# A change to a kernel

A Trainium2 kernel in raw Bass. Each change is traced through the code before it is run; then its result is given, and at the end why.

## The inputs

From the reference program:

~~~python
kernel_name = 'mk_decoder_postln_d2_seqx_r8_c4d401'
~~~

The reference program's inputs, by name, type and shape:

~~~text
x: float32 [16, 128, 128]
ctx_1024: float32 [16, 128, 128]
L0_attn_past_states: float32 [2, 1, 256, 128]
L0_attn_Wq: float32 [128, 128]
L0_attn_bq: float32 [128]
L0_attn_Wk: float32 [128, 128]
L0_attn_bk: float32 [128]
L0_attn_Wv: float32 [128, 128]
L0_attn_bv: float32 [128]
L0_attn_Wo: float32 [128, 128]
L0_attn_bo: float32 [128]
L0_attn_Wrq: float32 [128, 128]
L0_attn_brq: float32 [128]
L0_attn_Wrk: float32 [128, 128]
L0_attn_brk: float32 [128]
L0_attn_Wrv: float32 [128, 128]
L0_attn_brv: float32 [128]
L0_attn_Wg: float32 [256, 128]
L0_attn_bg: float32 [128]
L0_xattn_Wq: float32 [128, 128]
L0_xattn_bq: float32 [128]
L0_xattn_Wk: float32 [128, 128]
L0_xattn_bk: float32 [128]
L0_xattn_Wv: float32 [128, 128]
L0_xattn_bv: float32 [128]
L0_xattn_Wo: float32 [128, 128]
L0_xattn_bo: float32 [128]
L0_ffn_centroids: float32 [16, 128]
L0_ffn_expert_biases: float32 [16]
L0_ffn_Wr: float32 [16, 128, 128]
L0_ffn_br: float32 [16, 128]
L0_ffn_Ws: float32 [2, 128, 128]
L0_ffn_bs: float32 [2, 128]
L1_attn_g: float32 [1]
L1_attn_uv_w: float32 [640, 128]
L1_attn_gamma: float32 [2, 128]
L1_attn_beta: float32 [2, 128]
L1_attn_w_rel: float32 [255]
L1_attn_o_w: float32 [128, 256]
L1_attn_res_scale: float32 [128]
L1_xattn_Wq: float32 [128, 128]
L1_xattn_Wk: float32 [128, 128]
L1_xattn_Wv: float32 [128, 128]
L1_ffn_Wg: float32 [8, 128]
L1_ffn_ln_scale: float32 [8, 128]
L1_ffn_ln_bias: float32 [8, 128]
L1_ffn_W1: float32 [8, 128, 32]
L1_ffn_b1: float32 [8, 32]
L1_ffn_W2: float32 [8, 32, 128]
L1_ffn_b2: float32 [8, 128]
~~~

## The kernel

This version passes the check below. Parts that the changes do not touch are left out, as marked.

~~~python
from contextlib import ExitStack
import numpy as np
import concourse.bass as bass
from concourse import mybir
F32 = mybir.dt.float32
BF16 = mybir.dt.bfloat16
ALU = mybir.AluOpType
ACT = mybir.ActivationFunctionType
AX_X = mybir.AxisListType.X
P = 128
B = 16
NH, HD = 16, 8
# ... lines 13 to 68 left out
    def after(self, name, count):
        return self[name], self.counted[name] + count
class Chip:
    pass
def declare(nc, ctx):
# ... lines 74 to 151 left out
    c.QT = c.shared[:, 0:n_q].bitcast(BF16).rearrange("p (g j t) -> p g j t", g=2, j=NJ)
# ... lines 153 to 165 left out
    c.left = sb("left", [P, 3, 4 * P])
    c.qk_parts = sb("qk_parts", [P, 2, 3, 4 * P], BF16)
    c.warm = sb("warm", [P, 2])
    c.negmax = sb("negmax", [P, 2, NH], BF16)
    c.neg_T = sb("neg_T", [NH, 2, P], BF16)
# ... lines 171 to 181 left out
    c.gate = sb("gate", [P, PAIR])
# ... lines 183 to 187 left out
    c.route = sb("route", [P, 7, 4, NE])
# ... lines 189 to 237 left out
    s.own("load_", "first turn past out rest rows")
# ... lines 239 to 241 left out
    s.own("cross_", "x_norm keep x_turned x_t out_prod out stats")
# ... lines 243 to 247 left out
    each = ("x0=32 x1=16 x2=16 qt0=192 qt1=192 kt0=192 kt1=192 v_proj v maxprod*2 max*2 max_turned neg negd0=128 "
            "negd1=128 score*2 exp*2 pv*2 ctx o_turned recip norm ctx_turned ctx_t")
    s.share([("self_", each), ("cross_", each)])
    for which in ("q_", "k_"):
        s.share([(ph + which, "proj=4 hi=4 rest=4 mid=4 lo=4") for ph in ("self_", "cross_")])
# ... lines 253 to 260 left out
    s.share([
        ("rec_", "ctx_sum=32 maxprod=256 neg=32 max_turned=32 exp=128 score=256 ctx=32 pv=128 ctx_t=8 max=256 recip=32 norm=32 y=8 "
                 "o_turned=32 stats=8 ctx_turned=8 none=0 gate_prod=8 tanh=8 diff=8 mixed=8 "
                 "qt0 qt1 negd0 negd1 negd2 negd3 gate mix out_turned"),
# ... lines 265 to 268 left out
        ("top_", "never=0 x_turned=8 x_t=8 hidden=8 gelu=8 logits_prod=8 xs=16 turned=8 none=0 choice=40 mask_t=8 masked=8 out=8 "
                 "rows=8 nothing=0 out_prod=8"),
# ... lines 271 to 282 left out
def rest(c, dve, name, g, bias, parts, left):
# ... lines 284 to 287 left out
    nc.vector.scalar_tensor_tensor(left, split_bank(c, name, g), bias, parts[:, 0, :], ALU.add, ALU.subtract)\
        .then_inc(s[name + "rest"], 1)
def middle_act(c, act, name, g, parts, left):
    nc, s = c.nc, c.sem
    act.wait_ge(*s.after(name + "rest", g + 1))
    nc.scalar.copy(parts[:, 1, :], left).then_inc(s[name + "mid"], 1)
def low_dve(c, dve, name, g, parts, left):
    nc, s = c.nc, c.sem
    dve.wait_ge(*s.after(name + "mid", g + 1))
    nc.vector.tensor_tensor(parts[:, 2, :], left, parts[:, 1, :], ALU.subtract).then_inc(s[name + "lo"], 1)
def middle_low_pool(c, pool, name, g, parts, left):
    s = c.sem
    pool.wait_ge(*s.after(name + "rest", g + 1))
    pool.tensor_copy(parts[:, 1, :], left).then_inc(s[name + "mid"], 1)
    pool.wait_ge(*s.after(name + "mid", g + 1))
    pool.tensor_tensor(parts[:, 2, :], left, parts[:, 1, :], ALU.subtract).then_inc(s[name + "lo"], 1)
# ... lines 304 to 310 left out
def group_of(i):
    return i // 4, (i // 4) % 2, (i % 4) * P
LAST = B + 4
def attention_pe(c, pe, ph, more=None, lead=None):
    nc, s = c.nc, c.sem
    cross = ph == "cross_"
    x_T, kv_T = (c.xq_T, c.xk_T) if cross else (c.xk_T, c.xk_T)
# ... lines 318 to 321 left out
    def project_q(g, *waits):
        if not cross:
# ... lines 324 to 328 left out
    def project_k(g, *waits):
        pe.wait_ge(*s.after(ph + "x%d" % (g % 3), 16 * (g // 3 + 1)))
        project(ph + "k_", g, (c.w_xqk if cross else c.w_qk)[:, 1, :], c.xk_T[:, g % 3, :], *waits)
    def project_v(i):
        g, _, at_ = group_of(i)
# ... lines 334 to 339 left out
        nc.tensor.matmul(c.v_cols, c.xk_T[:, g % 3, at_:at_ + P], c.w_xv[:, :] if cross else c.w_v[:, :],
# ... lines 341 to 348 left out
    def max_scores(i, half):
        g, gp, at_ = group_of(i)
        if half == 0 and i % 4 == 0:
            pe.wait_ge(*s.after(ph + "qt%d" % gp, 96 * (g // 2 + 1)))
            pe.wait_ge(*s.after(ph + "kt%d" % gp, 96 * (g // 2 + 1)))
        if half or i:
            pe.wait_ge(*s.after(ph + "max", 2 * i + half))
        for a in range(4):
            for r in range(2):
                j = 4 * half + a
                last = nc.tensor.matmul(c.max_banks[r][:, a * P:(a + 1) * P], c.QT[64 * r:64 * r + 62, gp, j, at_:at_ + P],
                                        c.KT[64 * r:64 * r + 62, gp, j, at_:at_ + P], start=True, stop=True)
        last.then_inc(s[ph + "maxprod"], 1)
    def turn_max(i):
# ... lines 363 to 365 left out
        elif i:
            pe.wait_ge(*s.after(ph + "neg", i))
        nc.tensor.transpose(c.neg_cols[0:NH, :], c.negmax[:, i % 2, :], c.ident_b[:, :]).then_inc(s[ph + "max_turned"], 1)
    def scores(i, half):
        g, gp, at_ = group_of(i)
        if half == 0:
            pe.wait_ge(*s.after(ph + "negd%d" % (i % 2), 16 * (i // 2 + 1)))
            if i == 0 and not cross:
# ... lines 374 to 376 left out
        for a in range(4):
            for r in range(2):
                j = 4 * half + a
                last = nc.tensor.matmul(c.score_banks[r][:, a * P:(a + 1) * P], c.KT[64 * r:64 * r + 64, gp, j, at_:at_ + P],
                                        c.QT[64 * r:64 * r + 64, gp, j, at_:at_ + P], start=True, stop=True)
        last.then_inc(s[ph + "score"], 1)
    def values(i, half):
        pe.wait_ge(*s.after(ph + "exp", 2 * i + half + 1))
        if half == 0:
# ... lines 386 to 388 left out
            elif not cross:
# ... lines 390 to 407 left out
    def turn_norm(i):
        pe.wait_ge(*s.after(ph + "norm", i + 1))
        if cross and i:
            pe.wait_ge(*s.after("cross_out", i))
        elif i + 3 <= B:
            pe.wait_ge(*s.after(ph + "neg", i + 3))
# ... lines 414 to 424 left out
    def cross_out(i):
        pe.wait_ge(*s.after("cross_ctx_t", i + 1))
        pe.wait_ge(*s.after("cross_neg", min(i + 4, B)))
        g, gp, at_ = group_of(i)
        nc.tensor.matmul(c.out_cols, c.ctx_T[:, gp, at_:at_ + P], c.w_xo[:, :], start=True, stop=True)\
# ... lines 430 to 438 left out
    def window(t):
        if cross:
# ... lines 441 to 471 left out
    if cross:
# ... lines 473 to 481 left out
    for t in range(LAST + (1 if cross else 0)):
# ... lines 483 to 490 left out
        if cross and 0 <= t - 4 < B:
# ... lines 492 to 502 left out
            project_v(t)
        window(t)
        if 0 <= t - 2 < B:
            values(t - 2, 1)
        if t < B:
            turn_max(t)
        elif lead:
            lead(t, 2)
        if more:
            more(t)
def attention_act(c, act, ph, more=None):
    nc, s = c.nc, c.sem
    cross = ph == "cross_"
    bias = c.b_xqk if cross else c.b_qk
    def high_of(name, which, g):
        if g:
            act.wait_ge(*s.after(ph + "%st%d" % (name, (g - 1) % 2), 96 * ((g - 1) // 2 + 1)))
        high(c, act, ph + name + "_", g, bias[:, which:which + 1], c.qk_parts[:, which])
    def exp(i, half):
        act.wait_ge(*s.after(ph + "score", 2 * i + half + 1))
        if i >= 2:
            act.wait_ge(*s.after(ph + "pv", 2 * i + half - 3))
        nc.scalar.activation(c.probs[:, (2 * i + half) % 4, :], c.score_pairs[0], ACT.Exp, scale=HEAD_SCALE)\
            .then_inc(s[ph + "exp"], 1)
    def copy_ctx(i):
        act.wait_ge(*s.after(ph + "pv", 2 * i + 2))
        if i >= 2:
            act.wait_ge(*s.after(ph + "o_turned", i - 1))
        nc.scalar.copy(c.o_T[:, i % 2, :], c.ctx_bank).then_inc(s[ph + "ctx"], 1)
    def copy_norm(i):
        g, gp, at_ = group_of(i)
        act.wait_ge(*s.after(ph + "ctx_turned", i + 1))
        if not cross and g >= 2 and i % 4 == 0:
            act.wait_ge(*s.after("self_out_proj", g - 1))
        if cross and i >= 8:
            act.wait_ge(*s.after("cross_out_prod", i - 7))
        nc.scalar.copy(c.ctx_T[:, gp, at_:at_ + P], c.norm_cols).then_inc(s[ph + "ctx_t"], 1)
    def copy_neg(i):
        act.wait_ge(*s.after(ph + "max_turned", i + 1))
# ... lines 542 to 551 stand in the diff
            .then_inc(s["self_out"], 1)
    def high_rq(g):
        if g == 3:
            act.wait_ge(*s.after("past_kt", 96))
        high(c, act, "rq_", g, c.b_rq[:, 0:1], c.rq_parts[:, g])
    def copy_x(g):
        act.wait_ge(*s.after("cross_x_turned", g + 1))
        if g >= 2:
            act.wait_ge(*s.after("cross_q_proj", g - 1))
        nc.scalar.copy(c.xq_T[:, g % 2, :], c.proj_bank).then_inc(s["cross_x_t"], 1)
    def window(t):
        if cross:
            if t % 4 == 0 and t < 12:
                high_of("q", 0, t // 4 + 1)
            if t % 4 == 1 and t < 12:
                high_of("k", 1, t // 4 + 1)
            if t % 4 == 3 and t < 8:
                copy_x(t // 4 + 2)
            return
        if t % 4 == 0 and t < 12:
            high_of("q", 0, t // 4 + 1)
        if t % 4 == 1 and t < 12:
            high_of("k", 1, t // 4 + 1)
        if t == 6:
            high(c, act, "past_", 0, c.b_rk[:, 0:1], c.rq_parts[:, 3])
        if t in (10, 14, 16, 19):
            high_rq({10: 0, 14: 1, 16: 2, 19: 3}[t])
        if t in (7, 11, 15, 18):
            copy_out({7: 0, 11: 1, 15: 2, 18: 3}[t])
    if cross:
        high_of("k", 1, 0)
        middle_act(c, act, "cross_k_", 0, c.qk_parts[:, 1], c.left[:, 1, :])
        copy_x(0)
        high_of("q", 0, 0)
        middle_act(c, act, "cross_q_", 0, c.qk_parts[:, 0], c.left[:, 0, :])
        copy_x(1)
    else:
        act.wait_ge(*s.after("load_first", c.n_load_first * 16))
        high_of("q", 0, 0)
        middle_act(c, act, "self_q_", 0, c.qk_parts[:, 0], c.left[:, 0, :])
        high_of("k", 1, 0)
        middle_act(c, act, "self_k_", 0, c.qk_parts[:, 1], c.left[:, 1, :])
        act.wait_ge(*s.after("set_zero", 2))
        spread_rows(c, act, "self_k_", 0, c.KT[:, 0], c.qk_parts[:, 1], K_ORDER, "self_kt0")
    for t in range(LAST + 1):
        if 0 <= t - 2 < B:
# ... lines 598 to 604 stand in the diff
            exp(t - 2, 1)
        if 0 <= t - 3 < B:
            copy_norm(t - 3)
        if 0 <= t - 2 < B:
            copy_ctx(t - 2)
        if more:
            more(t)
def attention_dve(c, dve, ph, more=None, lead=None):
    nc, s = c.nc, c.sem
    cross = ph == "cross_"
    bias = c.b_xqk if cross else c.b_qk
    b_v = c.b_xv if cross else c.b_v
    def rest_of(name, which, g):
        rest(c, dve, ph + name + "_", g, bias[:, which:which + 1], c.qk_parts[:, which], c.left[:, which, :])
    def rest_rq(g):
        if g == 0:
            dve.wait_ge(*s.after("past_lo", 1))
        rest(c, dve, "rq_", g, c.b_rq[:, 0:1], c.rq_parts[:, g], c.left[:, 2, :])
    def add_v_bias(i):
        dve.wait_ge(*s.after(ph + "v_proj", i + 1))
        if i >= 4:
            dve.wait_ge(*s.after(ph + "pv", 2 * i - 6))
        nc.vector.tensor_tensor(c.V[:, i % 4, :, 0:HD], c.v_cols.rearrange("p (h d) -> p h d", h=NH),
                                b_v[:, :].rearrange("p (h d) -> p h d", h=NH), ALU.add).then_inc(s[ph + "v"], 1)
    def halves():
        dve.wait_ge(*s.after("load_past", c.n_load_past * 16))
        nc.vector.tensor_scalar(c.b_rv_half[:, :], c.b_rv[:, :], 0.5, None, ALU.mult).then_inc(s["set_bias"], 1)
        nc.vector.tensor_scalar(c.b_g_half[:, :], c.b_g[:, :], 0.5, None, ALU.mult).then_inc(s["set_bias"], 1)
    def past_v():
        dve.wait_ge(*s.after("past_v_proj", 1))
        dve.wait_ge(*s.after("set_bias", 2))
        for t in range(4):
            last = nc.vector.scalar_tensor_tensor(
                c.rV[:, t, :, 0:HD], c.proj_bank[:, t * P:(t + 1) * P].rearrange("p (h d) -> p h d", h=NH), 0.5,
                c.b_rv_half[:, :].rearrange("p (h d) -> p h d", h=NH), ALU.mult, ALU.add)
        last.then_inc(s["past_v"], 1)
    def maximum(i, half):
        dve.wait_ge(*s.after(ph + "maxprod", 2 * i + half + 1))
        if half == 0 and i >= 2:
# ... lines 644 to 647 left out
    def normalise(i):
        dve.wait_ge(*s.after(ph + "o_turned", i + 1))
        turned = c.misc.rearrange("p (h v) -> p h v", h=NH)
        nc.vector.reciprocal(c.recip[:, i % 2, :], turned[:, :, HD]).then_inc(s[ph + "recip"], 1)
        dve.wait_ge(*s.after(ph + "recip", i + 1))
        if i >= 2:
            dve.wait_ge(*s.after(ph + "ctx_turned", i - 1))
        nc.vector.scalar_tensor_tensor(c.ctx[:, i % 2, :].rearrange("p (h d) -> p h d", h=NH), turned[:, :, 0:HD],
                                       2.0 if cross else 1.0,
                                       c.recip[:, i % 2, :].unsqueeze(2).broadcast_to([P, NH, HD]), ALU.mult, ALU.mult)\
            .then_inc(s[ph + "norm"], 1)
# ... lines 659 to 672 left out
    def window(t):
# ... lines 674 to 677 left out
        if cross:
# ... lines 679 to 681 left out
        if t == 6:
            rest(c, dve, "past_", 0, c.b_rk[:, 0:1], c.rq_parts[:, 3], c.left[:, 2, :])
# ... lines 684 to 686 left out
            prepare_dve(c, dve)
        if t in (10, 14, 16, 19):
            rest_rq({10: 0, 14: 1, 16: 2, 19: 3}[t])
    if cross:
        rest_of("k", 1, 0)
        dve.wait_ge(*s.after("ln1_rstd", 1))
        for i in range(4):
            norm_x(i)
        low_dve(c, dve, "cross_k_", 0, c.qk_parts[:, 1], c.left[:, 1, :])
        rest_of("q", 0, 0)
        for i in range(4, 8):
            norm_x(i)
        low_dve(c, dve, "cross_q_", 0, c.qk_parts[:, 0], c.left[:, 0, :])
    else:
        rest_of("q", 0, 0)
        low_dve(c, dve, "self_q_", 0, c.qk_parts[:, 0], c.left[:, 0, :])
        rest_of("k", 1, 0)
        low_dve(c, dve, "self_k_", 0, c.qk_parts[:, 1], c.left[:, 1, :])
    for t in range(LAST + 1):
        if t < B:
            maximum(t, 0)
        elif lead:
            lead(t, 0)
        if cross and 0 <= t - 4 < B:
            add_out(t - 4)
        if 0 <= t - 3 < B:
            normalise(t - 3)
        if t:
            window(t - 1)
        if t < B:
            maximum(t, 1)
            add_v_bias(t)
        elif lead:
            lead(t, 1)
        if cross and t + 8 < B:
            norm_x(t + 8)
        if cross and 0 <= t - 4 < B:
            statistics(t - 4)
        if lead and t >= B:
            lead(t, 2)
        if more:
            more(t)
def attention_pool(c, pool, ph):
    s = c.sem
    cross = ph == "cross_"
    def residual(i):
# ... lines 733 to 754 stand in the diff
    cross = ph == "cross_"
    def load(g):
        if g >= 3:
            sp.wait_ge(*s.after(ph + "v_proj", 4 * (g - 3) + 4))
            sp.wait_ge(*s.after(ph + "k_proj", g - 2))
        sp.dma_start(c.xk_T[:, g % 3, :].rearrange("p (b t) -> p b t", b=4),
                     x_T[4 * g:4 * g + 4].rearrange("b p t -> p b t")).then_inc(s[ph + "x%d" % (g % 3)], 16)
    def queries(g):
        if g >= 2:
            sp.wait_ge(*s.after(ph + "score", 8 * (g - 1)))
        elif cross:
            sp.wait_ge(*s.after("rec_score", 4 * STEPS * (g + 3)))
        spread_rows(c, sp, ph + "q_", g, c.QT[:, g % 2], c.qk_parts[:, 0], Q_ORDER, ph + "qt%d" % (g % 2))
    def keys(g):
        if g >= 2:
            sp.wait_ge(*s.after(ph + "score", 8 * (g - 1)))
        elif cross:
            sp.wait_ge(*s.after("self_score", 2 * B))
        spread_rows(c, sp, ph + "k_", g, c.KT[:, g % 2], c.qk_parts[:, 1], K_ORDER, ph + "kt%d" % (g % 2))
    load(0)
    if cross:
        load(1)
        load(2)
        keys(0)
        queries(0)
    else:
        others("first")
        load(1)
        sp.wait_ge(*s.after("set_zero", 2))
        queries(0)
        others("rows")
    for t in range(B + 2):
        if t % 4 == 2 and t < 12:
            queries(t // 4 + 1)
        if t % 4 == 3 and t < 12:
            keys(t // 4 + 1)
        if others:
            others(t)
        if t == 0 and not cross:
            load(2)
        if t == 4:
            load(3)
        if t == 14 and not cross:
            past_queries_sp(c, sp, 0)
        if not cross and t == 8:
# ... lines 800 to 802 left out
ALL_STEPS = NPAIR * STEPS
def max_place(m):
    return m // STEPS, (m % STEPS) // 2, m % 2
class PastPE:
# ... lines 807 to 810 left out
    def max_scores(self, m, r):
# ... lines 812 to 822 left out
        self.nc.tensor.matmul(c.max_banks[r], c.QT[64 * r:64 * r + 62, g % 2, j, off:off + P],
# ... lines 824 to 843 left out
    def scores(self, n, k, r, more):
# ... lines 845 to 859 left out
        for a in range(2):
            last = self.nc.tensor.matmul(c.score_pairs[i % 2][:, r * 512 + a * PAIR:r * 512 + (a + 1) * PAIR],
                                         c.rKT[64 * r:64 * r + 64, 2 * g + a, t * P:(t + 1) * P],
                                         c.QT[64 * r:64 * r + 64, (n // 2) % 2, 2 * g + a,
                                              (n % 2) * PAIR:(n % 2 + 1) * PAIR], start=True, stop=True)
            if a == 0 and more:
# ... lines 866 to 914 left out
    def run(self):
        self.lead(LEAD - self.ahead)
        self.turn_max(0, 0)
        for n in range(NPAIR):
            for k in range(STEPS):
                i = STEPS * n + k
                more = self.ahead < ALL_STEPS
                self.scores(n, k, 1, more)
                if i >= 2:
                    self.values((i - 2) // STEPS, (i - 2) % STEPS)
                self.scores(n, k, 0, more)
                self.ahead += more
                if i == 0:
                    self.turn_max(0, 1)
                if k == 2 and n:
                    self.turn_ctx(n - 1, 3)
                if k in (3, 7):
                    self.turn_max(n, k // 4 + 2)
                if k == 5 and n:
                    self.turn_sum(n - 1)
                if k in (6, 10, 14):
                    self.turn_ctx(n, k // 4 - 1)
                if k == 9 and n:
                    self.gate_product(n - 1)
                if k in (11, 15) and n + 1 < NPAIR:
                    self.turn_max(n + 1, k // 4 - 2)
                if k == 13 and n:
                    self.turn_out(n - 1)
        n = NPAIR - 1
        self.values(n, STEPS - 2)
        self.values(n, STEPS - 1)
        self.turn_ctx(n, 3)
        self.turn_sum(n)
        self.gate_product(n)
        self.turn_out(n)
def past_attention_act(c, act):
# ... lines 951 to 974 left out
    def tanh(n):
# ... lines 976 to 982 left out
        nc.scalar.activation(c.gate[:, :], c.gate_t[:, :], ACT.Copy, bias=0.5, scale=0.5).then_inc(s["rec_gate"], 1)
# ... lines 984 to 1006 left out
class PastDVE:
# ... lines 1008 to 1028 left out
    def normalise(self, n, g):
        c, dve, nc, s = self.c, self.dve, self.nc, self.s
        dve.wait_ge(*s.after("rec_o_turned", n * 4 + (g + 1)))
        turned = c.misc.rearrange("p (q v) -> p q v", v=HV)
        nc.vector.reciprocal(c.recip[:, 0, :], turned[:, :, HD]).then_inc(s["rec_recip"], 1)
        dve.wait_ge(*s.after("rec_recip", n * 4 + (g + 1)))
        if g > 0 or n:
            dve.wait_ge(*s.after("rec_ctx_sum", n * 4 + g))
        nc.vector.tensor_tensor(c.o8[:, :, :, :].rearrange("p v a (q d) -> p (v a q) d", d=HD), turned[:, :, 0:HD],
                                c.recip[:, 0, :].unsqueeze(2).broadcast_to([P, NH, HD]), ALU.mult)\
            .then_inc(s["rec_norm"], 1)
# ... lines 1040 to 1051 left out
    def run(self):
        self.lead(LEAD - self.ahead)
        for n in range(NPAIR):
            for k in range(STEPS):
                more = self.ahead < ALL_STEPS
                if more:
                    self.maximum(0)
                if more:
                    self.maximum(1)
                if k == 2 and n:
                    self.normalise(n - 1, 3)
                if k in (6, 10, 14):
                    self.normalise(n, k // 4 - 1)
                if k == 13 and n:
                    self.add_residual(n - 1)
                if k == 15 and n:
                    self.statistics(n - 1)
        n = NPAIR - 1
        self.normalise(n, 3)
        self.add_residual(n)
        self.statistics(n)
def past_attention_pool(c, pool):
# ... lines 1074 to 1080 left out
    def mix(n):
# ... lines 1082 to 1086 left out
        pool.tensor_tensor(c.mixed[:, :], c.gate[:, :], c.diff[:, :], ALU.mult).then_inc(s["rec_mixed"], 1)
# ... lines 1088 to 1101 left out
def past_queries_sp(c, sp, g):
# ... lines 1103 to 1107 left out
    spread_rows(c, sp, "rq_", g, c.QT[:, g % 2], c.rq_parts[:, g], Q_ORDER, "rec_qt%d" % (g % 2))
def past_attention_sp(c, sp):
# ... lines 1110 to 1112 left out
    def rows(n, q):
        sp.wait_ge(*s.after("rec_neg", 4 * n + q + 1))
        off = (n % 2) * PAIR
        for past in range(NP_PAST):
            sp.dma_start(c.QT[62 + past:P:64, (n // 2) % 2, 2 * q:2 * q + 2, off:off + PAIR],
                         c.rec_neg_T[4 * past:4 * past + 4, q, :]).then_inc(s["rec_negd%d" % q], 16)
    rows(0, 0)
    rows(0, 1)
    queries(1)
    for n in range(NPAIR):
        for q in (2, 3):
            rows(n, q)
        if n in (2, 4):
            queries(n // 2 + 1)
        if n + 1 < NPAIR:
            for q in (0, 1):
                rows(n + 1, q)
# ... lines 1130 to 1200 left out
def late_ln_pool(c, pool, ph, g, count, kind="plain", wide=4):
# ... lines 1202 to 1241 left out
class MoePE:
# ... lines 1243 to 1296 left out
    def in_cross(self, t):
        if t == 11:
            self.turn_x(0)
        if t == 12:
            self.logits(0)
        if t == 15:
            self.turn_gates(0)
        if t == 17:
            self.turn_x(1)
            self.head(0)
        if t == 18:
            self.logits(1)
        if t >= 17:
            self.expert(0, 2 * (t - 17))
            self.expert(0, 2 * (t - 17) + 1)
# ... lines 1312 to 1329 left out
class MoeACT:
# ... lines 1331 to 1336 left out
    def exp(self, g):
        c, act, s = self.c, self.act, self.s
        act.wait_ge(*s.after("moe_route_d", ROUTE_D * g + 3))
        self.nc.scalar.activation(c.route[:, 1], c.route[:, 2], ACT.Exp).then_inc(s["moe_exp"], 1)
# ... lines 1341 to 1354 left out
    def in_cross(self, t):
        if t == 11:
            self.copy_x(0)
        if t == 13:
            self.exp(0)
        if t == 15:
            self.copy_gates(0)
        if t == 17:
            self.copy_x(1)
        if t == 20:
            self.exp(1)
# ... lines 1366 to 1375 left out
class MoeDVE:
# ... lines 1377 to 1388 left out
    def after(self, g, k):
        self.dve.wait_ge(*self.s.after("moe_route_d", ROUTE_D * g + k))
    def routed(self, ins):
        ins.then_inc(self.s["moe_route_d"], 1)
    def add_bias(self, g):
# ... lines 1394 to 1397 left out
        self.routed(self.nc.vector.tensor_tensor(
            c.route[:, 0], route_bank(c, g)[:, 0:4 * NE].rearrange("p (v e) -> p v e", v=4),
            c.b_expert[:, :].unsqueeze(1).broadcast_to([P, 4, NE]), ALU.add))
    def best(self, g, k):
        c = self.c
        self.after(g, k - 1)
        self.routed(self.nc.vector.tensor_reduce(c.route_max[:, 0], c.route[:, 0], AX_X, ALU.max))
    def shift(self, g):
        c = self.c
        self.after(g, 2)
        self.routed(self.nc.vector.tensor_tensor(c.route[:, 2], c.route[:, 0], self.over(c.route_max[:, 0]), ALU.subtract))
    def equal(self, g, k):
        c = self.c
        self.after(g, k - 1)
        self.routed(self.nc.vector.tensor_tensor(c.route[:, 3], c.route[:, 0], self.over(c.route_max[:, 0]), ALU.is_equal))
    def first(self, g, which):
        c, dve, s = self.c, self.dve, self.s
        dve.wait_ge(*s.after("moe_route_p", ROUTE_P * g + which + 1))
        self.routed(self.nc.vector.tensor_reduce(c.route_max[:, 1], c.route[:, 4], AX_X, ALU.max))
    def chosen(self, g, k, which):
        c = self.c
        self.after(g, k - 1)
        self.routed(self.nc.vector.tensor_tensor(c.route[:, 5 + which], c.route[:, 4], self.over(c.route_max[:, 1]), ALU.is_equal))
    def leave_out(self, g):
        c = self.c
        self.after(g, 6)
        self.routed(self.nc.vector.scalar_tensor_tensor(c.route[:, 0], c.route[:, 5], -BIG, c.route[:, 0], ALU.mult, ALU.add))
    def total(self, g):
        c, dve, s = self.c, self.dve, self.s
        dve.wait_ge(*s.after("moe_exp", g + 1))
        self.routed(self.nc.vector.reduce_sum(c.route_max[:, 2], c.route[:, 1], AX_X))
# ... lines 1429 to 1444 left out
    def in_cross(self, t):
        if t in (8, 12, 16, 20):
            self.aggregate(t // 4 - 2)
        if t in (12, 19):
            self.add_bias(t // 19)
            self.best(t // 19, 2)
            self.shift(t // 19)
            self.equal(t // 19, 4)
        if t in (13, 20):
            self.first(t // 20, 0)
            self.chosen(t // 20, 6, 0)
            self.leave_out(t // 20)
            self.best(t // 20, 8)
            self.equal(t // 20, 9)
        if t == 14:
            self.first(0, 1)
            self.chosen(0, 11, 1)
            self.total(0)
            self.inverse(0)
        if t >= 17:
            self.scale(0, 2 * (t - 17))
            self.scale(0, 2 * (t - 17) + 1)
# ... lines 1467 to 1490 left out
                    self.equal(g + 1, 4)
                if e == 8:
                    self.first(g + 1, 0)
                    self.chosen(g + 1, 6, 0)
                    self.leave_out(g + 1)
                if e == 9:
                    self.best(g + 1, 8)
                    self.equal(g + 1, 9)
                if e == 10:
                    self.first(g + 1, 1)
                    self.chosen(g + 1, 11, 1)
                    self.total(g + 1)
                    self.inverse(g + 1)
class MoePool:
    def __init__(self, c, pool):
        self.c, self.pool, self.s = c, pool, c.sem
    def normalise(self, g):
        late_ln_pool(self.c, self.pool, "ln2_", g, g + 1)
        for i in range(4 * g, 4 * g + 4):
            normalise_pool(self.c, self.pool, "moe_", i)
    def rank(self, g, which):
        c, pool, s = self.c, self.pool, self.s
        pool.wait_ge(*s.after("moe_route_d", ROUTE_D * g + (9 if which else 4)))
        pool.tensor_tensor(c.route[:, 4], c.route[:, 3], c.expert_rank[:, 0:NE].unsqueeze(1).broadcast_to([P, 4, NE]), ALU.mult)\
            .then_inc(s["moe_route_p"], 1)
    def gate(self, g):
        c, pool, s = self.c, self.pool, self.s
        def step(k, ins):
            ins.then_inc(s["moe_route_p"], 1)
            pool.wait_ge(*s.after("moe_route_p", ROUTE_P * g + k))
        pool.wait_ge(*s.after("moe_route_d", ROUTE_D * g + 11))
        step(3, pool.tensor_tensor(c.route[:, 5], c.route[:, 5], c.route[:, 6], ALU.add))
        pool.wait_ge(*s.after("moe_route_d", ROUTE_D * g + 13))
        step(4, pool.tensor_tensor(c.route[:, 5], c.route[:, 5], c.route[:, 1], ALU.mult))
        if g >= 2:
            pool.wait_ge(*s.after("moe_gates_turned", g - 1))
        step(5, pool.tensor_tensor(c.gate_tok[:, g % 2], c.route[:, 5],
                                   c.route_max[:, 3].unsqueeze(2).broadcast_to([P, 4, NE]), ALU.mult))
    def route(self, g):
        self.rank(g, 0)
        self.rank(g, 1)
        self.gate(g)
    def run(self):
        self.normalise(0)
        self.route(0)
        self.normalise(1)
        self.normalise(2)
        self.route(1)
        self.normalise(3)
        for g in range(1, NGROUP):
            if g + 1 < NGROUP:
                self.route(g + 1)
            late_ln_pool(self.c, self.pool, "ln3_", g - 1, g, "norm")
def moe_sp(c, sp, gates):
    s = c.sem
    for n in range(NE * NGROUP):
        g, e = n // NE, n % NE
        if e == 0:
            sp.wait_ge(*s.after("moe_gates_t", g + 1))
            sp.dma_start(gates[g], c.gates_T[0:NE, g % 2, :]).then_inc(s["moe_gates_out"], 16)
            sp.wait_ge(*s.after("moe_gates_out", 16 * (g + 1)))
        if n == 0:
            sp.wait_ge(*s.after("rec_score", 2 * ALL_STEPS))
            sp.wait_ge(*s.after("rec_pv", ALL_STEPS))
        if n >= SPREAD:
            sp.wait_ge(*s.after("moe_scaled", n - SPREAD + 1))
        sp.dma_start(c.gate_rows[:, n % SPREAD, :], gates[g, e:e + 1, :].broadcast_to([P, GROUP]))\
            .then_inc(s["moe_row%d" % (n % SPREAD)], 16)
PAIRS = B // 2
ONE_AT, TOP_AT = PAIRS, 2 * PAIRS
LATE_STEPS = TOP_AT + PAIRS + 5
def lag(t, start, back):
    p = t - start - back
    return p if 0 <= p < PAIRS else None
def both(x):
    return x.unsqueeze(1).broadcast_to([P, 2, P])
class GauPE:
    def __init__(self, c, pe):
        self.c, self.pe, self.nc, self.s = c, pe, c.nc, c.sem
    def turn_x(self, p):
        c, pe, s = self.c, self.pe, self.s
        pe.wait_ge(*s.after("gau_xs", 2 * p + 2))
        pe.wait_ge(*(s.after("gau_x_t", p) if p else s.after("moe_x_t", NGROUP)))
        for v in range(2):
            last = self.nc.tensor.transpose(c.banks[:, 2, v * P:(v + 1) * P], c.x_s[:, p % 2, v, :], c.ident_f[:, :])
        last.then_inc(s["gau_x_turned"], 1)
    def project(self, p):
# ... lines 1578 to 1663 left out
class GauDVE:
# ... lines 1665 to 1695 left out
    def gate(self, p):
        c, dve, s = self.c, self.dve, self.s
        dve.wait_ge(*s.after("gau_av", p + 1))
        dve.wait_ge(*s.after("gau_u", p + 1))
        if p >= 2:
            dve.wait_ge(*s.after("gau_out_prod", p - 1))
        self.nc.vector.scalar_tensor_tensor(c.h[:, p % 2], c.banks[:, 6, :].rearrange("p (n t) -> p n t", n=2), 1.0 / P,
                                            c.u2[:, p % 3], ALU.mult, ALU.mult).then_inc(s["gau_h"], 1)
# ... lines 1704 to 1714 left out
    def step(self, t):
        for stage, back in ((self.kernel_matrix, 3), (self.add_out, 5), (self.keep, 1), (self.turn, 1), (self.rope, 1), (self.gate, 3)):
# ... lines 1717 to 1875 left out
class OnePool:
    def __init__(self, c, pool):
        self.c, self.pool, self.s = c, pool, c.sem
    def normalise(self, p):
        if p % 2 == 0:
            late_ln_pool(self.c, self.pool, "ln4_", p // 2, p + 2)
        for i in (2 * p, 2 * p + 1):
            normalise_pool(self.c, self.pool, "one_", i)
    def step(self, t):
        if lag(t, ONE_AT, -1) is not None:
            self.normalise(lag(t, ONE_AT, -1))
# ... lines 1887 to 1949 left out
class TopACT:
# ... lines 1951 to 1974 left out
    def normalise(self, p):
        c, act, s = self.c, self.act, self.s
        act.wait_ge(*s.after("top_xs", 2 * p + 2))
        for i in (2 * p, 2 * p + 1):
            y = column(c.Y[:, i:i + 1, :])
            self.nc.scalar.activation(y, y, ACT.Identity, bias=c.mean[:, i:i + 1], scale=c.rstd[:, i:i + 1]).then_inc(s["top_xn"], 1)
    def step(self, t):
        for stage, back in ((self.scale_x, 0), (self.gelu, 1), (self.copy_x, 0), (self.normalise, 2)):
# ... lines 1983 to 1985 left out
class TopDVE:
# ... lines 1987 to 2026 left out
    def normalise(self, p):
        c, dve, s = self.c, self.dve, self.s
        dve.wait_ge(*s.after("ln6_ln", LN_STEPS["plain"] * (p + 1)))
        for i in (2 * p, 2 * p + 1):
            y = column(c.Y[:, i:i + 1, :])
            last = self.nc.vector.tensor_scalar(y, y, c.mv[:, i, 0:1], c.rstd[:, i:i + 1], ALU.subtract, ALU.mult)
        last.then_inc(s["store_norm"], 1)
    def step(self, t):
        for stage, back in ((self.add_out, 4), (self.choose, 1), (self.copy_mask, 2), (self.mask_hidden, 2)):
            if lag(t, TOP_AT, back) is not None:
                stage(lag(t, TOP_AT, back))
            if stage == self.add_out and lag(t, TOP_AT, 5) is not None:
                self.normalise(lag(t, TOP_AT, 5))
# ... lines 2040 to 2045 left out
    def step(self, t):
        if lag(t, TOP_AT, -1) is not None:
            self.statistics(lag(t, TOP_AT, -1))
        if lag(t, TOP_AT, 4) is not None:
            late_ln_pool(self.c, self.pool, "ln6_", lag(t, TOP_AT, 4), lag(t, TOP_AT, 4) + 1, wide=2)
def store_sp(c, sp, out):
    s = c.sem
    for p in range(PAIRS):
        sp.wait_ge(*s.after("store_norm", p + 1))
        sp.dma_start(out[2 * p:2 * p + 2].rearrange("b t d -> t b d"), c.Y[:, 2 * p:2 * p + 2, :]).then_inc(s["store_out"], 16)
    sp.wait_ge(*s.after("store_out", 16 * PAIRS))
def late_pe(c, pe, moe):
    gau, one, top = GauPE(c, pe), OnePE(c, pe), TopPE(c, pe)
    for g in range(NGROUP):
        moe.group(g, gau)
    for t in range(1, LATE_STEPS):
        gau.step(t)
        if t == 1:
            moe.turn_out(NGROUP - 1)
        one.step(t)
        top.step(t)
def late_act(c, act, moe):
    gau, one, top = GauACT(c, act), OneACT(c, act), TopACT(c, act)
    for g in range(NGROUP):
        moe.group(g, gau)
    for t in range(1, LATE_STEPS):
        gau.step(t)
        one.step(t)
        top.step(t)
def late_dve(c, dve, moe):
    gau, one, top = GauDVE(c, dve), OneDVE(c, dve), TopDVE(c, dve)
    for g in range(NGROUP):
        moe.group(g, gau)
    for t in range(1, LATE_STEPS):
        gau.step(t)
        if t == 1:
            moe.add_out(NGROUP - 1)
            late_ln_dve(c, dve, "ln3_", "moe_out", range(B - 4, B - 2), NGROUP)
            late_ln_dve(c, dve, "ln3_", "moe_out", range(B - 2, B), NGROUP)
            aggregate_dve(c, dve, "ln3_", range(B - 4, B), 2 * NGROUP)
        one.step(t)
        top.step(t)
def late_pool(c, pool):
    gau, one, top = GauPool(c, pool), OnePool(c, pool), TopPool(c, pool)
    MoePool(c, pool).run()
    for t in range(LATE_STEPS):
        gau.step(t)
        one.step(t)
        top.step(t)
def program(nc, a, gates, out):
    with ExitStack() as ctx:
        c = declare(nc, ctx)
        load_first = [(c.w_qk, "w_qk"), (c.b_qk, "b_qk")]
        load_turn = [(c.ident_b, "ident_b"), (c.w_v, "w_v"), (c.b_v, "b_v"), (c.ident_f, "ident_f")]
        load_past = [(c.past_T, "past_T"), (c.w_rk, "w_rk"), (c.b_rk, "b_rk"), (c.w_rv, "w_rv"), (c.b_rv, "b_rv"),
                     (c.b_g, "b_g")]
        load_out = [(c.w_o, "w_o"), (c.b_o, "b_o"), (c.w_rq, "w_rq"), (c.b_rq, "b_rq")]
        load_rest = [(c.ln_w, "ln_w"), (c.w1_raw, "w1_raw"), (c.b1_raw, "b1_raw"), (c.w_g, "w_g"),
                     (c.w_xqk, "w_xqk"), (c.b_xqk, "b_xqk"), (c.w_xv, "w_xv"), (c.b_xv, "b_xv"),
                     (c.w_xo, "w_xo"), (c.b_xo, "b_xo"), (c.w_cent, "w_cent"),
                     (c.b_expert, "b_expert"), (c.expert_rank, "expert_rank"), (c.w_r, "w_r"), (c.b_r, "b_r"),
                     (c.w_s, "w_s"), (c.b_s, "b_s"), (c.w_ub, "w_ub"), (c.w_v2, "w_v2"),
                     (c.w_o2, "w_o2"), (c.rel_bias, "rel_bias"), (c.res_scale, "res_scale"), (c.gb, "gb"),
                     (c.cos, "cos"), (c.sin, "sin"), (c.w_q1, "w_q1"), (c.w_k1, "w_k1"), (c.w_v1, "w_v1"),
                     (c.w_gate1, "w_gate1"), (c.w2, "w2"), (c.b2, "b2"), (c.expert_rows, "expert_rows")]
        c.n_load_first, c.n_load_turn, c.n_load_past = len(load_first), len(load_turn), len(load_past)
        c.n_load_out, c.n_load_rest = len(load_out), len(load_rest) + 1
        block = ctx.enter_context(nc.Block())
        s = c.sem
        def load_all(eng, group, signal):
            for dst, name in group:
                eng.dma_start(dst[tuple(slice(None) for _ in dst.shape)], a[name]).then_inc(s[signal], 16)
        @block.sync
        def _(sp):
            def others(step):
                if step == "first":
                    load_all(sp, load_first, "load_first")
                elif step == "rows":
                    sp.wait_ge(*s.after("set_zero_rest", 3))
                    sp.dma_start(c.KT[63:P:64], a["key_rows"]).then_inc(s["load_rows"], 16)
                    for past in range(NP_PAST):
                        sp.dma_start(c.rKT[62 + past:P:64], a["past_rows"][past]).then_inc(s["load_rows"], 16)
                elif step == 0:
                    load_all(sp, load_past, "load_past")
                elif step == 1:
                    load_all(sp, load_out, "load_out")
                elif step < 13:
# ... lines 2133 to 2137 left out
            attention_sp(c, sp, "cross_", a["ctx_T"])
# ... lines 2139 to 2142 left out
        def _(pe):
            past = PastPE(c, pe)
            attention_pe(c, pe, "self_", lead=past.lead_in_self)
            past.run()
            moe = MoePE(c, pe)
            attention_pe(c, pe, "cross_", moe.in_cross)
            late_pe(c, pe, moe)
        @block.scalar
        def _(act):
            load_all(act, load_turn, "load_turn")
            act.wait_ge(*s.after("set_warm", 1))
            nc.scalar.activation(c.warm[:, 1:2], c.warm[:, 0:1], ACT.Exp)
            attention_act(c, act, "self_")
            past_attention_act(c, act)
            ln_act(c, act, "ln1_")
            moe = MoeACT(c, act)
            attention_act(c, act, "cross_", moe.in_cross)
            late_act(c, act, moe)
        @block.vector
        def _(dve):
            nc.vector.memset(c.warm[:, 0:1], 0.0).then_inc(s["set_warm"], 1)
            nc.vector.memset(c.QK_words[:, 0, :], 0.0).then_inc(s["set_zero"], 1)
            nc.vector.memset(c.QK_words[:, 2, :], 0.0).then_inc(s["set_zero"], 1)
            past = PastDVE(c, dve)
            attention_dve(c, dve, "self_", lead=past.lead_in_self)
            past.run()
            ln_dve(c, dve, "ln1_", "rec_stats", NPAIR)
            moe = MoeDVE(c, dve)
            attention_dve(c, dve, "cross_", moe.in_cross)
            late_dve(c, dve, moe)
        @block.gpsimd
        def _(pool):
            pool.memset(c.V[:, :, :, HD:HV], 0.0).then_inc(s["set_memset"], 1)
            pool.memset(c.QK_words[:, 1, :], 0.0).then_inc(s["set_zero_rest"], 1)
            pool.memset(c.QK_words[:, 3, :], 0.0).then_inc(s["set_zero_rest"], 1)
            pool.memset(c.rKT_words, 0.0).then_inc(s["set_zero_rest"], 1)
            pool.memset(c.rV[:, :, :, HD:HV], 0.0).then_inc(s["set_memset"], 1)
            pool.memset(c.gates_T[:, :, :], 0.0).then_inc(s["set_memset"], 1)
            pool.memset(c.mask[:, :, :, :], 0.0).then_inc(s["set_memset"], 1)
            pool.memset(c.minus_half[:, :], -0.5).then_inc(s["set_memset"], 1)
            pool.wait_ge(*s.after("set_memset", 5))
            pool.memset(c.V[:, :, :, HD:HD + 1], 1.0).then_inc(s["set_memset"], 1)
            pool.memset(c.rV[:, :, :, HD:HD + 1], 1.0).then_inc(s["set_memset"], 1)
            attention_pool(c, pool, "self_")
            prepare_pool(c, pool)
            gau_tables(c, pool)
            past_attention_pool(c, pool)
            attention_pool(c, pool, "cross_")
            late_pool(c, pool)
def kernel(**inputs):
    import ml_dtypes
    import concourse.bacc as _bacc
    from concourse.bass_utils import run_bass_kernel_spmd as _run
    x = {k: np.asarray(v) for k, v in inputs.items()}
    def tiled(v):
        return np.ascontiguousarray(np.tile(v[None, :], (P, 1)))
    row = np.arange(P)
    key_rows = np.ones((2, 2, NJ, 4 * P), ml_dtypes.bfloat16)
    past_rows = np.zeros((NP_PAST, 2, NJ, NP_PAST, S_PAST), ml_dtypes.bfloat16)
    for p in range(NP_PAST):
        past_rows[p, :, :, p, :] = 1
    by_row = np.array([(2 * j + r) * HD + d for r in range(2) for d in range(HD) for j in range(NJ)])
    expert_rows = np.zeros((P, 2, P), ml_dtypes.bfloat16)
    for n in range(2):
        expert_rows[n * 4 + row // HX, n, row] = 1
    half = P // 2
    inv_freq = (10000.0 ** (np.arange(half) / half)).astype(np.float32)
    angle = (np.arange(P, dtype=np.float32)[None, :] * inv_freq[row % half][:, None]).astype(np.float32)
    swapped = (row + half) % P
    uv = x["L1_attn_uv_w"]
    host = {
        "x": x["x"],
        "x_T": x["x"].transpose(0, 2, 1),
        "past_T": x["L0_attn_past_states"].reshape(NP_PAST * S_PAST, P).T,
        "w_qk": np.stack([x["L0_attn_Wq"][:, by_row], x["L0_attn_Wk"][:, by_row]], axis=1),
        "b_qk": np.stack([x["L0_attn_bq"][by_row], x["L0_attn_bk"][by_row]], axis=1),
        "w_v": x["L0_attn_Wv"],
        "b_v": tiled(x["L0_attn_bv"]),
        "w_o": x["L0_attn_Wo"],
        "b_o": x["L0_attn_bo"][:, None],
        "w_rq": x["L0_attn_Wrq"][:, by_row],
        "b_rq": x["L0_attn_brq"][by_row][:, None],
        "w_rk": x["L0_attn_Wrk"][:, by_row],
        "b_rk": x["L0_attn_brk"][by_row][:, None],
        "w_rv": x["L0_attn_Wrv"],
        "b_rv": tiled(x["L0_attn_brv"]),
        "w_g": x["L0_attn_Wg"].reshape(2, P, P).transpose(1, 0, 2),
        "b_g": x["L0_attn_bg"][:, None],
        "ctx_T": x["ctx_1024"].transpose(0, 2, 1),
        "w_xqk": np.stack([x["L0_xattn_Wq"].T[:, by_row], x["L0_xattn_Wk"].T[:, by_row]], axis=1),
        "b_xqk": np.stack([x["L0_xattn_bq"][by_row], x["L0_xattn_bk"][by_row]], axis=1),
# ... lines 2234 to 2279 left out
~~~

## The check

Each version is built for the chip and then run in the instruction-level simulator with its race detector on. The run must end, and the outputs must be finite and agree with the reference within bounds. A version can fail by a data race, a semaphore race, a deadlock, NaN or inf, wrong values, a read of memory that it has not written, or a refusal by the build. The simulator fills memory that was never written with NaN and refuses most reads of bytes that still belong to an earlier tile.

## Change 1, to the kernel above

~~~diff
--- before.py
+++ after.py
@@ -542,10 +542,6 @@
         if i >= 2:
             act.wait_ge(*s.after(ph + "negd%d" % (i % 2), 16 * (i // 2)))
         nc.scalar.copy(c.neg_T[:, i % 2, :], c.neg_cols[0:NH, :]).then_inc(s[ph + "neg"], 1)
-    def rows(i):
-        g, gp, at_ = group_of(i)
-        act.wait_ge(*s.after(ph + "neg", i + 1))
-        act.dma_start(c.QT[63:P:64, gp, :, at_:at_ + P], c.neg_T[:, i % 2, :]).then_inc(s[ph + "negd%d" % (i % 2)], 16)
     def copy_out(g):
         act.wait_ge(*s.after("self_out_proj", g + 1))
         nc.scalar.activation(c.out_T[:, g * GROUP:(g + 1) * GROUP], c.proj_bank, ACT.Identity, bias=c.b_o[:, 0:1])\
@@ -598,7 +594,6 @@
             exp(t - 2, 0)
         if 0 <= t - 1 < B:
             copy_neg(t - 1)
-            rows(t - 1)
         if t:
             window(t - 1)
         if 0 <= t - 2 < B:
@@ -733,22 +728,26 @@
         pool.wait_ge(*s.after("cross_x_norm", i + 1))
         pool.tensor_tensor(column(c.Y[:, i:i + 1, :]), c.xn4[:, (i // 4) % 2, i % 4, :], c.b_xo[:, :], ALU.add)\
             .then_inc(s["cross_keep"], 1)
+    def rows(i):
+        g, gp, at_ = group_of(i)
+        pool.wait_ge(*s.after(ph + "neg", i + 1))
+        pool.dma_start(c.QT[63:P:64, gp, :, at_:at_ + P], c.neg_T[:, i % 2, :]).then_inc(s[ph + "negd%d" % (i % 2)], 16)
     if cross:
         for i in range(8):
             residual(i)
-    for g in range(1, 4):
-        middle_low_pool(c, pool, ph + "q_", g, c.qk_parts[:, 0], c.left[:, 0, :])
-        if cross and g < 3:
-            residual(4 * g + 4)
-            residual(4 * g + 5)
-        middle_low_pool(c, pool, ph + "k_", g, c.qk_parts[:, 1], c.left[:, 1, :])
-        if cross and g < 3:
-            residual(4 * g + 6)
-            residual(4 * g + 7)
-        if not cross and g == 2:
+    for t in range(LAST):
+        if t < B:
+            rows(t)
+        if t % 4 == 0 and t < 12:
+            middle_low_pool(c, pool, ph + "q_", t // 4 + 1, c.qk_parts[:, 0], c.left[:, 0, :])
+        if t % 4 == 1 and t < 12:
+            middle_low_pool(c, pool, ph + "k_", t // 4 + 1, c.qk_parts[:, 1], c.left[:, 1, :])
+        if cross and t + 8 < B:
+            residual(t + 8)
+        if not cross and t == 6:
             middle_low_pool(c, pool, "past_", 0, c.rq_parts[:, 3], c.left[:, 2, :])
-    if not cross:
-        for g in range(4):
+        if not cross and t in (10, 14, 16, 19):
+            g = (10, 14, 16, 19).index(t)
             middle_low_pool(c, pool, "rq_", g, c.rq_parts[:, g], c.left[:, 2, :])
 def attention_sp(c, sp, ph, x_T, others=None):
     s = c.sem
~~~

### Trace

1. Hunks in order.
 - ACT `rows(i)` is deleted. It waited on `neg` and issued a DMA from `c.neg_T[:, i % 2, :]` to `c.QT[63:P:64, gp, :, at_:at_ + P]`, incrementing `negd0`/`negd1` by 16.
 - The call `rows(t - 1)` leaves the ACT loop.
 - Pool gains the same `rows(i)`, with the DMA now issued by `pool`.
 - Pool's loop over `g` becomes `for t in range(LAST)` with LAST = 20. Each trip has `rows(t)` for t < 16, q parts at t = 0, 4, 8 and k parts at t = 1, 5, 9. Cross trips have `residual(t + 8)` for t < 8. Self trips have the past parts at t = 6 and the rq parts at 10, 14, 16, 19.

2. Is the new DMA legal on Pool? The destination is 2 partitions x 8 j x 128 elements of QT, which is bitcast to BF16. The source is 16 x 128 of `neg_T`, declared BF16. Both sides hold 2048 elements, nothing is cast and nothing is transposed. The Trainium skill's DMA page says a GpSimd-issued DMA has all 16 engines post +1, so +16 holds. The operand question closes there.

3. Does the copy into `neg_T` still precede the read? `pool.wait_ge(*s.after(ph + "neg", i + 1))` waits on the increment carried by `nc.scalar.copy(c.neg_T[:, i % 2, :], ...)`. For reuse, `copy_neg(i)` with i >= 2 waits `negd%d >= 16 * (i // 2)`. For i = 2 that is negd0 >= 16, from rows(0). For i = 15 it is negd1 >= 112, the seventh odd DMA, rows(13). Both directions are ordered.

4. Is the write to QT rows 63 and 127 ordered after the old readers? rows(8) overwrites the columns of gp 0 that scores(0) read. neg 9 follows max_turned 9, a PE instruction, and PE has issued scores(0) long before it; the tensor engine page says matmuls start and complete in program order. The removed ACT wait on its own `neg` guarded only the DMA that moved with it. No race shows here.

5. Self phase, first trips.
 - Pool t = 0: rows(0) waits neg 1, from ACT t = 1 `copy_neg(0)`. Then q_1 waits `self_q_rest` 2, which comes from the DVE window; ACT supplies `high_of("q", 0, 1)` in window(0) after `copy_neg(0)`.
 - Pool t = 1: rows(1) waits neg 2. ACT t = 2 runs `exp(0, 0)` first, needing score 1, needing negd0 16, which is rows(0), already issued.
 No cycle arises.

6. Self phase, middle and last trips.
 - t = 10: rows(10), then rq 0, whose rest is in DVE window(10) at DVE t = 11. DVE also waits `past_lo`, done by Pool at t = 6. rows(11) comes later and is not needed by ACT t = 11 or DVE t = 11.
 - t = 19: rq 3, matched by window(19) at ACT and DVE t = 20.
 The PE lines placing the rq projections are left out. On the printed lines the self phase advances.

7. Cross phase, residuals. `residual(i)` waits `cross_x_norm` i + 1. DVE runs norm_x(0..7) before its loop and `norm_x(t + 8)` at trip t. Pool runs residual(0..7) before its loop, so xn4's eight slots are freed early, and residual(15) at Pool t = 7 needs DVE t = 7. This closes, subject to the left-out `norm_x` body.

8. Cross phase, what Pool does after the loop. `program` gives Pool `attention_pool(c, pool, "cross_")` and then `late_pool(c, pool)`, whose first work is `MoePool(c, pool).run()`: `normalise(0)`, then `route(0)`, which starts with `rank(0, 0)`. Previously this function ended after the k_3 parts and held no wait on late `neg` values. Now it ends only after rows(15), which waits `cross_neg` 16. Question: does any engine need MoePool's work before neg 16 can happen?

9. DVE runs `attention_dve(c, dve, "cross_", moe.in_cross)`, calling `more(t)` at the end of each trip.
 - At t = 12: `add_bias(0)`, `best`, `shift`, `equal`, bringing `moe_route_d` to 4.
 - At t = 13: `self.first(0, 0)`, whose first line is `dve.wait_ge(*s.after("moe_route_p", ROUTE_P * g + which + 1))`, so moe_route_p >= 1.
 The printed increments of `moe_route_p` are in `MoePool.rank` and `MoePool.gate`; the first is `rank(0, 0)`.

10. Where is Pool at that moment? DVE has finished maximum(13, 0) and maximum(13, 1). ACT can at most do copy_neg(13), so neg reaches 14. Pool can issue rows(13), which waits 14. rows(14) then waits neg 15. That needs max_turned 15, which needs the maxima of i = 14; these come from DVE `maximum(14, 0)` and `maximum(14, 1)` at DVE t = 14, after `more(13)`.

11. The circle: DVE at t = 13 waits for moe_route_p 1; Pool gives it only after rows(14) and rows(15); rows(14) waits for neg 15; neg 15 needs DVE t = 14. Every link is a program-order or semaphore link, so it does not depend on timing.

12. It may stop even earlier. At PE t = 11, `turn_x(0)` turns the MoE input, which `MoePool.normalise(0)` on Pool makes through `normalise_pool(..., "moe_", i)`. The wait lines of `turn_x` are left out. If PE waits there, max_scores(12) never issues, neg stops at 12, and Pool stays at rows(12). Either way the same queue is blocked by the same kind of circle.

13. Could the old order have had the same circle? Pool's old cross work ended with k_3, whose rest is in DVE window(9). Pool was then free for `normalise(0)` and `rank(0, 0)` before DVE t = 13. The circle is new with `rows` standing in Pool's queue.

14. Weighing. The moved DMA is legal and ordered, and the self phase advances. In the cross phase Pool is held until neg 16 while DVE, whose maxima lead to neg 15 and 16, waits at t = 13 for Pool's routing step. That is certain on every schedule and comes before any output is stored. The forecast is a hang.

Verdict before the run: it deadlocks (chance of passing: 3 in 100).

### Result

The version deadlocked.

~~~text
DeadlockException: Deadlock detected!
simulate(): machine quiescent with 6 timeline(s) still parked — deadlock:
  Core 0: PE waits for PL, PL waits for ACT, ACT waits for PE.
  Core 0: PE is stuck at I-4887 (EventSemaphore, just before kernel.py:1255): moe_xn (Sem195) is 0 and must be >= 4. PL I-10452 (TensorScalarPtr, kernel.py:1230) would add 1, but comes 7 instructions after I-10438, where PL is stuck; 15 more instructions would add to it.
  Core 0: PL is stuck at I-10438 (DMACopy, kernel.py:734): self_neg (Sem154) is 27 and must be >= 28. ACT I-7333 (TensorCopy, kernel.py:544) would add 1, but comes 4 instructions after I-7327, where ACT is stuck; 4 more instructions would add to it.
  Core 0: ACT is stuck at I-7327 (TensorCopy, kernel.py:1335): moe_x_turned (Sem196) is 0 and must be >= 1. PE I-4891 (Matmult, kernel.py:1255) would add 1, but comes 4 instructions after I-4887, where PE is stuck; 3 more instructions would add to it.
  Core 0: DVE is stuck at I-9029 (EventSemaphore, just before kernel.py:640): self_maxprod (Sem151) is 56 and must be >= 57. PE I-4912 (Matmult, kernel.py:359) would add 1, but comes 22 instructions after I-4887, where PE is stuck; 7 more instructions would add to it.
  Core 0: SP is stuck at I-407 (DMACopy, kernel.py:1549): moe_gates_t (Sem203) is 0 and must be >= 1. ACT I-7391 (TensorCopy, kernel.py:1346) would add 1, but comes 42 instructions after I-7327, where ACT is stuck; 3 more instructions would add to it.
~~~

## Trying a fix

Step 12 found this circle, one trip late. Self_neg 28 is cross neg 12 after 16 self ones, so Pool stands at rows(11). ACT stops in copy_x(0); PE turn_x(0) needs moe_xn 4 from MoePool.normalise(0). A repair that keeps `rows` on Pool can interleave that work, and the ranks and gate, with rows.

~~~diff
--- before.py
+++ after.py
@@ -722,5 +722,5 @@
         if more:
             more(t)
-def attention_pool(c, pool, ph):
+def attention_pool(c, pool, ph, more=None):
     s = c.sem
     cross = ph == "cross_"
@@ -750,4 +750,6 @@
             g = (10, 14, 16, 19).index(t)
             middle_low_pool(c, pool, "rq_", g, c.rq_parts[:, g], c.left[:, 2, :])
+        if more:
+            more(t)
 def attention_sp(c, sp, ph, x_T, others=None):
     s = c.sem
@@ -1530,7 +1532,14 @@
         self.rank(g, 1)
         self.gate(g)
+    def in_cross(self, t):
+        if t == 10:
+            self.normalise(0)
+        if t == 12:
+            self.rank(0, 0)
+        if t == 13:
+            self.rank(0, 1)
+        if t == 14:
+            self.gate(0)
     def run(self):
-        self.normalise(0)
-        self.route(0)
         self.normalise(1)
         self.normalise(2)
@@ -2187,5 +2196,5 @@
             gau_tables(c, pool)
             past_attention_pool(c, pool)
-            attention_pool(c, pool, "cross_")
+            attention_pool(c, pool, "cross_", MoePool(c, pool).in_cross)
             late_pool(c, pool)
 def kernel(**inputs):
~~~

Pool now runs normalise(0) before rows(11), rank(0, 0) before rows(14), and rank(0, 1) and gate(0) before rows(15). Their inputs come from DVE trips 8, 12, 13 and 14, which need no later rows. The MoE order and all counts stay. The risk is a left-out wait in late_ln_pool, normalise_pool or the PE window, or a race that the deadlock hid; the self phase and the first cross rows already ran. Chance of passing: 88 in 100.

The patched version passed the check.

The pass confirms that the interleaved order runs to its end with correct outputs; the patched version was not run on a chip. The patch cures the fault and keeps every `rows` DMA on Pool. It gives up some freedom: `normalise(0)`, the ranks and `gate(0)` now queue behind `rows(10)`, `rows(12)`, `rows(13)` and `rows(14)`, and later rows queue behind them. No run tested the placements singly.

## Why change 1 failed

Pool's queue runs in order, so a wait inside `attention_pool` also holds back all that `late_pool` does afterwards. Work of that later part that PE, ACT or DVE needs before they can raise the next `neg` has to stand ahead of the `rows` that waits for it.

Before the change ACT issued `rows`, so Pool could reach `normalise(0)` and the ranks without late `neg` values.

The rule comes from the code's wait order and the message. A chip would hang too: the Trainium skill's page on debugging hangs lists unsatisfiable semaphore waits as a cause.

The trace in hindsight. Step 8 asked the deciding question; step 12 found the circle, but only as a possibility, because the waits of `turn_x` are left out. The ranking put a later circle first.

Step 12, "neg stops at 12, and Pool stays at rows(12)": neg stops at 11 and Pool at `rows(11)`, since `copy_x(0)` in ACT trip 11 precedes `copy_neg(11)`.

Step 14, "DVE, whose maxima lead to neg 15 and 16, waits at t = 13 for Pool's routing step": DVE is at trip 12, waiting for a product of `max_scores(12, 0)`. Steps 10 and 11 describe a state never reached; that second circle would also close, and `rank(0, 0)` at t = 12 in the patched version removes it.

The failing run settles the doubt on `turn_x` and confirms that the self phase finishes.

To carry over. When a per-trip wait is moved onto another engine's in-order queue, list what that queue does after the loop and check whether any engine inside the loop's trips needs that work first; check every consumer, starting with the earliest trip.
